# A change to a kernel

A Trainium2 kernel in Tile for eight cores. Each change is traced through the code before it is run; then its result is given, and at the end why.

## The inputs

From the reference program:

~~~python
kernel_name = 'mk_audio_tower_d1_tok_audfeat1024_r4_acee5c'
~~~

The reference program's inputs, by name, type and shape, before any split over the cores:

~~~text
x: bfloat16 [128, 125, 256]
L0_tok_Wv: bfloat16 [256, 256]
L0_tok_bv: bfloat16 [256]
L0_tok_Wo: bfloat16 [256, 256]
L0_tok_bo: bfloat16 [256]
L0_tok_decay_w: bfloat16 [32]
L0_attn_log_dt: bfloat16 [256]
L0_attn_log_A_real: bfloat16 [256, 32]
L0_attn_A_imag: bfloat16 [256, 32]
L0_attn_C: bfloat16 [256, 32, 2]
L0_attn_D: bfloat16 [256]
L0_ffn_rW1: bfloat16 [256, 1024]
L0_ffn_rb1: bfloat16 [1024]
L0_ffn_rW2: bfloat16 [1024, 1024]
L0_ffn_rb2: bfloat16 [1024]
L0_ffn_rW3: bfloat16 [1024, 8]
L0_ffn_rb3: bfloat16 [8]
L0_ffn_eW1: bfloat16 [8, 256, 1024]
L0_ffn_eb1: bfloat16 [8, 1024]
L0_ffn_eW2: bfloat16 [8, 1024, 256]
L0_ffn_eb2: bfloat16 [8, 256]
~~~

## The kernel

This version passes the check below. Lines that stand in the diff are not repeated here, as marked.

~~~python
import math
from contextlib import ExitStack
import numpy as np
import concourse.bass as bass
from concourse import mybir
F32 = mybir.dt.float32
F16 = mybir.dt.float16
BF16 = mybir.dt.bfloat16
ALU = mybir.AluOpType
ACT = mybir.ActivationFunctionType
AX = mybir.AxisListType
T_IN = 125
T = 126
D = 256
NB = 16
E = 8
CAP = 19
H = 1024
GB = 4
NG = NB // GB
GT = GB * T
SL = E * CAP
MAGIC = 12582912.0
TWO_PI = 6.2831850
KSC = 512.0
def input_shard_spec():
    ax = ("core_a", "core_b", "hbm")
    return {
        "x": (ax, None, None),
        "L0_attn_log_dt": (ax,),
        "L0_attn_log_A_real": (ax, None),
        "L0_attn_A_imag": (ax, None),
        "L0_attn_C": (ax, None, None),
        "L0_attn_D": (ax,),
    }
def _consts():
    f = np.arange(T) + 0.5
    ang = 2 * np.pi * np.outer(np.arange(T), f) / (2 * T)
    fc, fs = np.cos(ang), -np.sin(ang)
    c16 = np.zeros((128, 2 * 128 + 4 * T), np.float16)
    c16[:, 0:128] = np.eye(128)
    c16[:T, 128:128 + T] = np.triu(np.ones((T, T)), 1)
    c16[:T, 256:] = np.concatenate([fc, fs, fc.T, fs.T], axis=1)
    cf = np.zeros((128, 32 + T), np.float32)
    cf[:, 0:19] = np.arange(CAP) - 1000.0
    cf[:, 19] = -0.5
    cf[:, 20] = math.pi / 2
    for q in range(4):
        cf[32 * q:32 * q + 32, 24 + q] = 1.0
    cf[:, 32:] = np.arange(T)
    sel = np.kron(np.eye(4), np.ones((1, 32)))
    return c16, cf, sel
def kernel(tc, ins, outs):
    nc = tc.nc
    out = outs[0]
    import ml_dtypes
    bf = ml_dtypes.bfloat16
    c16_np, cf_np, sel_np = _consts()
    c_f16 = nc.inline_tensor(c16_np, name="c_f16")
    c_bf = nc.inline_tensor(np.eye(128).astype(bf), name="c_bf")
    c_f = nc.inline_tensor(cf_np, name="c_f")
    c_s = nc.inline_tensor(sel_np.astype(bf), name="c_s")
    c_z = nc.inline_tensor(np.zeros((256,), bf), name="c_z")
    x = ins["x"]
    g_ = lambda k: ins["L0_" + k]
    V = nc.vector
    mult, add, sub = ALU.mult, ALU.add, ALU.subtract
    with (
        tc.sbuf_pool(name="cst", bufs=1) as cp,
        tc.sbuf_pool(name="wrk", bufs=2) as wp,
        tc.psum_pool(name="ps", bufs=1) as pp,
        tc.tile_pool(name="dr", bufs=1, space=bass.MemoryType.DRAM) as dp,
        ExitStack() as late_stack,
    ):
        ph_stack = ExitStack()
        ph = ph_stack.enter_context(tc.sbuf_pool(name="ph", bufs=1))
        def se_ps(shape, dt=F32, name="se"):
            return pp.tile(shape, dt, name=name, tag="se", bufs=4)
        def mm_ps(shape, dt=F32, name="mm"):
            return pp.tile(shape, dt, name=name, tag="mm", bufs=3)
        def tp_ps(shape, dt, name="tp"):
            return pp.tile(shape, dt, name=name, tag="tp", bufs=1)
        ld = nc.sync.dma_start
        la = ph.tile([128, 8], BF16, name="la")
        ai = ph.tile([128, 8], BF16, name="ai")
        cc_ = ph.tile([128, 8, 2], BF16, name="cc_")
        ldt = ph.tile([4, 8], BF16, name="ldt")
        sel = ph.tile([4, 128], BF16, name="sel")
        cfs = cp.tile([128, 32 + T], F32, name="cfs")
        wbuf = dp.tile([288], BF16, name="wbuf")
# ... lines 91 to 131 stand in the diff
        ld(brow[80:96], g_("ffn_eb2")[:, :].rearrange("e (m p) -> (e m) p", p=128))
# ... lines 133 to 149 stand in the diff
        cnt = [0]
        def S():
# ... lines 152 to 161 stand in the diff
        th_b, na_b, rr = bt("th_b"), bt("na_b"), bt("rr")
# ... lines 163 to 185 stand in the diff
        V.tensor_scalar(ee, em, 1.0, None, add)
        V.tensor_tensor(den, eA, eA, mult)
        V.tensor_tensor(t3, ai[:], ai[:], mult)
        V.tensor_tensor(den, den, t3, add)
        V.reciprocal(den, den)
        V.tensor_scalar(den, den, 2.0 * KSC, None, mult)
        V.tensor_tensor(cr, cc_[:, :, 0], den, mult)
        V.tensor_tensor(ci, cc_[:, :, 1], den, mult)
        V.tensor_tensor(t2, s1, s1, mult)
        V.tensor_tensor(t2, t2, ee, mult)
        V.scalar_tensor_tensor(zr, t2, -2.0, em, mult, add)
        V.tensor_tensor(zi, ee, sb_, mult)
        V.tensor_tensor(t1, zi, ai[:], mult)
        V.tensor_tensor(t2, zr, eA, mult)
        V.tensor_tensor(wr_, t1, t2, sub)
        V.tensor_tensor(t3, zi, eA, mult)
        V.tensor_tensor(t4, zr, ai[:], mult)
        V.scalar_tensor_tensor(wi_, t3, -1.0, t4, mult, sub)
        V.tensor_tensor(t1, cr, wr_, mult)
        V.tensor_tensor(t2, ci, wi_, mult)
        V.tensor_tensor(CR, t1, t2, sub)
        V.tensor_tensor(t3, cr, wi_, mult)
        V.tensor_tensor(t4, ci, wr_, mult)
        V.scalar_tensor_tensor(CI, t3, -1.0, t4, mult, sub)
        crb = ph.tile([128, 8, 4], F16, name="crb")
        cib = ph.tile([128, 8, 4], F16, name="cib")
# ... lines 212 to 273 stand in the diff
        def evac_relu(dst, src, bias):
            ev[0] += 1
            if ev[0] % 2:
                nc.scalar.activation(dst, src, ACT.Relu, bias=bias)
            else:
                nc.vector.tensor_scalar(dst, src, bias, 0.0, ALU.add, ALU.max)
        def evac_copy(dst, src):
            ev[0] += 1
            if ev[0] % 2:
                nc.scalar.copy(dst, src)
            else:
                nc.vector.tensor_copy(dst, src)
        def ln(src, norm_src, dst, nm):
            st = wp.tile([T, 2, 6], F32, name="st" + nm)
            mv = wp.tile([T, 2, 2], F32, name="mv" + nm)
            rs = wp.tile([T, 2], F32, name="rs" + nm)
            for i in range(2):
                V.bn_stats(st[:, i], src[:, i])
                V.bn_aggr(mv[:, i], st[:, i])
            G.tensor_scalar(rs[:], mv[:, :, 1], 1e-5, None, add)
            G.tensor_tensor(rs[:], rs[:], cfs[:T, 19:20].to_broadcast([T, 2]), ALU.pow)
            for i in range(2):
# ... lines 296 to 329 stand in the diff
            V.tensor_tensor(pa[:].rearrange("p a b d -> p (a b) d"), us_, ks[:, 0].unsqueeze(1).to_broadcast([T, 4, D]), mult)
# ... lines 331 to 352 stand in the diff
                ps = mm_ps([128, GT], name="l1")
# ... lines 354 to 365 stand in the diff
                for k in range(8):
                    nc.tensor.matmul(lp[:, i], lhsT=h2[:, k, i * T:(i + 1) * T], rhs=rw3[:, k], start=False, stop=(k == 7), skip_group_check=True)
            lg = wp.tile([T, GB, E], F32, name="lg")
            V.tensor_copy(lg[:], lp[:])
            m8 = wp.tile([T, GB, 8], F32, name="m8")
            for i in range(GB):
                V.max(m8[:, i], lg[:, i])
            mask = wp.tile([T, GB, E], F16, name="mask")
            V.tensor_tensor(mask[:], lg[:], m8[:, :, 1:2].to_broadcast([T, GB, E]), ALU.is_ge)
# ... lines 375 to 387 stand in the diff
            Gt = wp.tile([T, GB, E, CAP], F16, name="G")
# ... lines 389 to 439 stand in the diff
                for i in range(2):
# ... lines 441 to 447 stand in the diff
                        nc.tensor.matmul(op[:, i], lhsT=GTt[:, 2 * c + i, hf], rhs=es[:, i, hf].rearrange("p a d -> p (a d)"), start=(hf == 0), stop=(hf == 1))
                b0 = g * GB + 2 * c
                og = lt.tile([T, 2, D], BF16, name="og")
                V.tensor_tensor(og[:], op[:], h_sb[:, b0:b0 + 2], add)
                every = lt.tile([T, 8, 2 * D], BF16, name="every")
                with tc.collective(replica_groups=[list(range(8))], shared_outs=[every[:]], sems=1) as cc:
                    cc.remote_dma_broadcast_einops(
                        every[:], og[:].rearrange("p b d -> p (b d)"), remote_sem=cc.sems[0], repeat="R p f -> S p R f"
                    )
                    cc.wait_inc(cc.sems[0], 16, acquire=[every[:]])
                for r in range(8):
                    nc.sync.dma_start(
# ... lines 460 to 489 stand in the diff
~~~

## The check

Each version is built for the chip and then run in the instruction-level simulator with its race detector on. The run must end, and the outputs must be finite and agree with the reference within bounds. A version can fail by a data race, a semaphore race, a deadlock, NaN or inf, wrong values, a read of memory that it has not written, or a refusal by the build. The simulator fills memory that was never written with NaN and refuses most reads of bytes that still belong to an earlier tile. Tile gives a tile its slot at its first write; tiles of one tag take their slots in the order in which the code first writes them, while other ready work may be reordered; a deadlock over slots is found when the kernel is built.

## Change 1, to the kernel above

~~~diff
--- before.py
+++ after.py
@@ -91,41 +91,42 @@
         wb = wbuf[:]
         w_in = g_("tok_decay_w")
         flat = lambda k, off, dims: bass.AP(g_(k), off, dims)
-        nc.scalar.dma_start(ldt[:], flat("attn_log_dt", 0, [[1, 4], [4, 8]]))
-        nc.scalar.dma_start(la[:], flat("attn_log_A_real", 0, [[1, 128], [128, 8]]))
-        nc.scalar.dma_start(ai[:], flat("attn_A_imag", 0, [[1, 128], [128, 8]]))
-        nc.scalar.dma_start(cc_[:], flat("attn_C", 0, [[2, 128], [256, 8], [1, 2]]))
-        ld(sel[:], c_s[:, :])
-        ld(cfs[:], c_f[:, :])
         zs = c_z[0:125]
-        ld(bass.AP(wb.tensor, wb.offset, [[157, 2], [1, 125]]), bass.AP(zs.tensor, 0, [[125, 2], [1, 125]]))
-        ld(wbuf[125:157], w_in[:])
-        x_sb = ph.tile([T_IN, NB, D], BF16, name="x_sb")
-        ld(x_sb[:, 0:GB], x[0:GB].rearrange("b t d -> t b d"))
+        wo = ph.tile([128, 2, D], BF16, name="wo")
+        wv = ph.tile([128, 2, D], BF16, name="wv")
         idb = cp.tile([128, 128], BF16, name="idb")
-        ld(idb[:], c_bf[:, :])
-        wo = ph.tile([128, 2, D], BF16, name="wo")
-        ld(wo[:], g_("tok_Wo")[:, :].rearrange("(a p) k -> p a k", p=128))
-        wv = ph.tile([128, 2, D], BF16, name="wv")
-        ld(wv[:], g_("tok_Wv")[:, :].rearrange("(a p) d -> p a d", p=128))
         wt = cp.tile([T_IN, T], BF16, name="wt")
         wtr = ph.tile([T_IN, T], BF16, name="wtr")
-        nc.scalar.dma_start(wtr[:], bass.AP(wb.tensor, wb.offset + 32, [[1, T_IN], [1, T]]))
+        x_sb = ph.tile([T_IN, NB, D], BF16, name="x_sb")
         c16 = cp.tile([128, 256 + 4 * T], F16, name="c16")
-        ld(c16[:], c_f16[:, :])
         idh = c16[:, 0:128]
         ustr = c16[:, 128:256]
         dft = [c16[:T, 256 + i * T:256 + (i + 1) * T] for i in range(4)]
         rows = ph.tile([1, 640], BF16, name="rows")
-        ld(rows[:, 0:256], g_("tok_bo")[:].unsqueeze(0))
-        ld(rows[:, 256:288], g_("attn_D")[:].unsqueeze(0))
-        ld(rows[:, 512:544], w_in[:].unsqueeze(0))
-        ld(rows[:, 544:552], g_("ffn_rb3")[:].unsqueeze(0))
         bvc = ph.tile([128, 2], BF16, name="bvc")
-        ld(bvc[:], g_("tok_bv")[:].rearrange("(a p) -> p a", p=128))
+        brow = ph.tile([96, 128], BF16, name="brow")
+        nc.scalar.dma_start(ldt[:], flat("attn_log_dt", 0, [[1, 4], [4, 8]]))
+        ld(sel[:], c_s[:, :])
+        nc.scalar.dma_start(la[:], flat("attn_log_A_real", 0, [[1, 128], [128, 8]]))
+        ld(cfs[:], c_f[:, :])
+        nc.scalar.dma_start(ai[:], flat("attn_A_imag", 0, [[1, 128], [128, 8]]))
+        ld(bass.AP(wb.tensor, wb.offset, [[157, 2], [1, 125]]), bass.AP(zs.tensor, 0, [[125, 2], [1, 125]]))
+        ld(wbuf[125:157], w_in[:])
+        ld(idb[:], c_bf[:, :])
+        ld(wo[:], g_("tok_Wo")[:, :].rearrange("(a p) k -> p a k", p=128))
+        ld(wv[:], g_("tok_Wv")[:, :].rearrange("(a p) d -> p a d", p=128))
+        ld(x_sb[:, 0:GB], x[0:GB].rearrange("b t d -> t b d"))
+        nc.scalar.dma_start(wtr[:], bass.AP(wb.tensor, wb.offset + 32, [[1, T_IN], [1, T]]))
+        ld(cc_[:], flat("attn_C", 0, [[2, 128], [256, 8], [1, 2]]))
+        ld(c16[:], c_f16[:, :])
+        gl = nc.gpsimd.dma_start
+        gl(bvc[:], g_("tok_bv")[:].rearrange("(a p) -> p a", p=128))
+        gl(rows[:, 0:256], g_("tok_bo")[:].unsqueeze(0))
+        gl(rows[:, 512:544], w_in[:].unsqueeze(0))
+        gl(rows[:, 256:288], g_("attn_D")[:].unsqueeze(0))
         for g in range(1, NG):
             ld(x_sb[:, g * GB:(g + 1) * GB], x[g * GB:(g + 1) * GB].rearrange("b t d -> t b d"))
-        brow = ph.tile([96, 128], BF16, name="brow")
+        ld(rows[:, 544:552], g_("ffn_rb3")[:].unsqueeze(0))
         ld(brow[0:8], g_("ffn_rb1")[:].rearrange("(m p) -> m p", p=128))
         ld(brow[8:16], g_("ffn_rb2")[:].rearrange("(m p) -> m p", p=128))
         ld(brow[16:80], g_("ffn_eb1")[:, :].rearrange("e (m p) -> (e m) p", p=128))
@@ -133,17 +134,20 @@
         rw1 = cp.tile([128, 2, H], BF16, name="rw1")
         ld(rw1[:], g_("ffn_rW1")[:, :].rearrange("(k p) h -> p k h", p=128))
         rw2 = cp.tile([128, 8, H], BF16, name="rw2")
-        for k in range(8):
-            ld(rw2[:, k], g_("ffn_rW2")[k * 128:(k + 1) * 128, :])
         rw3 = cp.tile([128, 8, E], BF16, name="rw3")
-        ld(rw3[:], g_("ffn_rW3")[:, :].rearrange("(k p) e -> p k e", p=128))
         ew1 = cp.tile([128, E, 2, H], BF16, name="ew1")
         ew2 = cp.tile([128, E, 8, D], BF16, name="ew2")
-        for e in range(E):
-            ld(ew1[:, e], g_("ffn_eW1")[e].rearrange("(k p) h -> p k h", p=128))
-            ld(ew2[:, e], g_("ffn_eW2")[e].rearrange("(k p) d -> p k d", p=128))
+        def load_big():
+            V.tensor_copy(rw2[0:1, 0, 0:1], ksl[0:1, 0:1])
+            for k in range(8):
+                ld(rw2[:, k], g_("ffn_rW2")[k * 128:(k + 1) * 128, :])
+            ld(rw3[:], g_("ffn_rW3")[:, :].rearrange("(k p) e -> p k e", p=128))
+            for e in range(E):
+                ld(ew1[:, e], g_("ffn_eW1")[e].rearrange("(k p) h -> p k h", p=128))
+                ld(ew2[:, e], g_("ffn_eW2")[e].rearrange("(k p) d -> p k d", p=128))
         ones = cp.tile([1, 128], F16, name="ones")
         V.memset(ones[:], 1.0)
+        G = nc.gpsimd
         dtp = se_ps([128, 8], name="dtp")
         nc.tensor.matmul(dtp[:], lhsT=sel[:], rhs=ldt[:], start=True, stop=True)
         sp = ph.tile([128, 28, 8], F32, name="sp")
@@ -152,10 +156,10 @@
             cnt[0] += 1
             return sp[:, cnt[0] - 1]
         dt, eA, na, b, th, tau = S(), S(), S(), S(), S(), S()
+        nc.scalar.activation(dt, dtp[:], ACT.Exp)
         nc.scalar.activation(eA, la[:], ACT.Exp)
-        nc.scalar.activation(dt, dtp[:], ACT.Exp)
+        V.tensor_tensor(na, eA, dt, mult)
         V.scalar_tensor_tensor(th, ai[:], 1.0 / (2 * math.pi), dt, mult, mult)
-        V.tensor_tensor(na, eA, dt, mult)
         BIG = [128, 8, T]
         lg_ = cfs[:, 32:32 + T].unsqueeze(1).to_broadcast(BIG)
         bt = lambda nm, d=F32: ph.tile(BIG, d, name=nm)
@@ -163,23 +167,42 @@
         fr, ab = th_b, rr
         en, cs, sn = bt("en", F16), bt("cs", F16), bt("sn", F16)
         vr, vi = cs, sn
+        G.tensor_tensor(na_b[:], na.unsqueeze(2).to_broadcast(BIG), lg_, mult)
         V.tensor_tensor(th_b[:], th.unsqueeze(2).to_broadcast(BIG), lg_, mult)
-        nc.gpsimd.tensor_tensor(na_b[:], na.unsqueeze(2).to_broadcast(BIG), lg_, mult)
         nc.scalar.activation(tau, na, ACT.Tanh, scale=0.5)
+        fr1, s1, sb_ = S(), S(), S()
+        V.tensor_scalar(fr1, th, MAGIC, MAGIC, add, sub)
         V.tensor_scalar(rr[:], th_b[:], MAGIC, MAGIC, add, sub)
+        V.tensor_tensor(fr1, th, fr1, sub)
         V.tensor_tensor(fr[:], th_b[:], rr[:], sub)
+        woT = ph.tile([128, 2, D], BF16, name="woT")
+        wtp = tp_ps([128, 2, D], BF16)
+        for a in range(2):
+            for k in range(2):
+                nc.tensor.transpose(wtp[:, k, a * 128:(a + 1) * 128], wo[:, a, k * 128:(k + 1) * 128], idb[:])
+        nc.scalar.copy(woT[:], wtp[:])
         nc.scalar.activation(en[:], na_b[:], ACT.Exp, scale=-1.0)
         V.scalar_tensor_tensor(ab[:], fr[:], -1.0, fr[:], mult, ALU.max)
+        wr0 = wtr[:]
+        V.tensor_copy(wt[:], bass.AP(wr0.tensor, wr0.offset + T - 1, [list(wr0.ap[0]), [-1, T]]))
+        wcp = mm_ps([128, 2, D], name="wcp")
+        for dch in range(2):
+            for k in range(2):
+                nc.tensor.matmul(
+                    wcp[:, dch], lhsT=wv[:, k, dch * 128:(dch + 1) * 128], rhs=woT[:, k],
+                    start=(k == 0), stop=(k == 1),
+                )
+        wct = ph.tile([128, 2, D], F16, name="wct")
+        bcp = mm_ps([1, D], name="bcp")
+        for k in range(2):
+            nc.tensor.matmul(bcp[:], lhsT=bvc[:, k:k + 1], rhs=woT[:, k], start=(k == 0), stop=(k == 1))
         nc.scalar.activation(sn[:], fr[:], ACT.Sin, scale=TWO_PI)
-        nc.scalar.activation(cs[:], ab[:], ACT.Sin, scale=-TWO_PI, bias=cfs[:, 20:21])
-        fr1, s1, sb_ = S(), S(), S()
-        V.tensor_scalar(fr1, th, MAGIC, MAGIC, add, sub)
-        V.tensor_tensor(fr1, th, fr1, sub)
         nc.scalar.activation(s1, fr1, ACT.Sin, scale=TWO_PI / 2)
         nc.scalar.activation(sb_, fr1, ACT.Sin, scale=TWO_PI)
+        nc.scalar.activation(cs[:], ab[:], ACT.Sin, scale=-TWO_PI, bias=cfs[:, 20:21])
+        nc.scalar.copy(wct[:], wcp[:])
         em, ee, zr, zi, t1, t2, t3, t4, den = S(), S(), S(), S(), S(), S(), S(), S(), S()
         cr, ci, wr_, wi_, CR, CI = S(), S(), S(), S(), S(), S()
-        G = nc.gpsimd
         V.tensor_scalar(t1, tau, 1.0, None, add)
         V.reciprocal(t1, t1)
         V.scalar_tensor_tensor(em, tau, -2.0, t1, mult, mult)
@@ -212,62 +235,44 @@
         mq = cfs[:, 24:28].unsqueeze(1).to_broadcast([128, 8, 4])
         V.tensor_tensor(crb[:], CR.unsqueeze(2).to_broadcast([128, 8, 4]), mq, mult)
         V.tensor_tensor(cib[:], CI.unsqueeze(2).to_broadcast([128, 8, 4]), mq, mult)
-        V.tensor_tensor(vr[:], en[:], cs[:], mult)
-        V.tensor_tensor(vi[:], en[:], sn[:], mult)
-        ktp = se_ps([T, 32], name="ktp")
-        for hh in range(8):
-            o = ktp[:, 4 * hh:4 * hh + 4]
-            nc.tensor.matmul(o, lhsT=vr[:, hh], rhs=crb[:, hh], start=True, stop=False)
-            nc.tensor.matmul(o, lhsT=vi[:, hh], rhs=cib[:, hh], start=False, stop=True)
-        kts = ph.tile([T, 32], F16, name="kts")
-        V.tensor_scalar(kts[:], ktp[:], 1.0 / KSC, None, mult)
-        V.scalar_tensor_tensor(kts[0:1], ktp[0:1], 1.0 / KSC, rows[:, 256:288], mult, add)
-        khp = se_ps([T, 2, 32], name="khp")
-        for c in range(2):
-            nc.tensor.matmul(khp[:, c], lhsT=dft[c], rhs=kts[:], start=True, stop=True)
-        ksl = ph.tile([T, 64], F16, name="ksl")
-        V.tensor_scalar(ksl[:], khp[:].rearrange("p c h -> p (c h)"), 1.0 / T, None, mult)
-        ksa = ph.tile([T, 8, 64], F16, name="ksa")
-        with tc.collective(replica_groups=[list(range(8))], shared_outs=[ksa[:]], sems=1) as cc:
-            cc.remote_dma_broadcast_einops(ksa[:], ksl[:], remote_sem=cc.sems[0], repeat="R p f -> S p R f")
-            cc.wait_inc(cc.sems[0], 16, acquire=[ksa[:]])
-        ks = ph.tile([T, 2, D], F16, name="ks")
-        V.tensor_copy(ks[:].rearrange("p c (r h) -> p c r h", r=8), ksa[:].rearrange("p r (c h) -> p c r h", c=2))
-        wr0 = wtr[:]
-        V.tensor_copy(wt[:], bass.AP(wr0.tensor, wr0.offset + T - 1, [list(wr0.ap[0]), [-1, T]]))
-        woT = ph.tile([128, 2, D], BF16, name="woT")
-        wtp = tp_ps([128, 2, D], BF16)
-        for a in range(2):
-            for k in range(2):
-                nc.tensor.transpose(wtp[:, k, a * 128:(a + 1) * 128], wo[:, a, k * 128:(k + 1) * 128], idb[:])
-        nc.scalar.copy(woT[:], wtp[:])
-        wcp = mm_ps([128, 2, D], name="wcp")
-        for dch in range(2):
-            for k in range(2):
-                nc.tensor.matmul(
-                    wcp[:, dch], lhsT=wv[:, k, dch * 128:(dch + 1) * 128], rhs=woT[:, k],
-                    start=(k == 0), stop=(k == 1),
-                )
-        wct = ph.tile([128, 2, D], F16, name="wct")
-        nc.scalar.copy(wct[:], wcp[:])
-        bcp = mm_ps([1, D], name="bcp")
-        for k in range(2):
-            nc.tensor.matmul(bcp[:], lhsT=bvc[:, k:k + 1], rhs=woT[:, k], start=(k == 0), stop=(k == 1))
         sw = ph.tile([1, 1], F32, name="sw")
         V.tensor_reduce(sw[:], rows[:, 512:544], AX.X, add)
-        bc2 = ph.tile([1, 2, D], F16, name="bc2")
-        V.scalar_tensor_tensor(bc2[:, 0], bcp[:], sw[:], rows[:, 0:256], mult, add)
-        G.tensor_copy(bc2[:, 1], bc2[:, 0])
-        btp = tp_ps([128, 96], BF16)
-        nc.tensor.transpose(btp[:], brow[:], idb[:96, :96])
+        bc = ph.tile([1, D], F16, name="bc")
+        V.scalar_tensor_tensor(bc[:], bcp[:], sw[:], rows[:, 0:256], mult, add)
+        V.tensor_tensor(vi[:], en[:], sn[:], mult)
+        V.tensor_tensor(vr[:], en[:], cs[:], mult)
+        ksl = ph.tile([T, 64], F16, name="ksl")
+        ksa = ph.tile([T, 8, 64], F16, name="ksa")
+        ks = ph.tile([T, 2, D], F16, name="ks")
+        def k_spectrum():
+            ktp = mm_ps([T, 32], name="ktp")
+            for hh in range(8):
+                o = ktp[:, 4 * hh:4 * hh + 4]
+                nc.tensor.matmul(o, lhsT=vr[:, hh], rhs=crb[:, hh], start=True, stop=False)
+                nc.tensor.matmul(o, lhsT=vi[:, hh], rhs=cib[:, hh], start=False, stop=True)
+            kts = ph.tile([T, 32], F16, name="kts")
+            V.tensor_scalar(kts[:], ktp[:], 1.0 / KSC, None, mult)
+            V.scalar_tensor_tensor(kts[0:1], ktp[0:1], 1.0 / KSC, rows[:, 256:288], mult, add)
+            khp = mm_ps([T, 2, 32], name="khp")
+            for c in range(2):
+                nc.tensor.matmul(khp[:, c], lhsT=dft[c], rhs=kts[:], start=True, stop=True)
+            V.tensor_scalar(ksl[:], khp[:].rearrange("p c h -> p (c h)"), 1.0 / T, None, mult)
+            with tc.collective(replica_groups=[list(range(8))], shared_outs=[ksa[:]], sems=1) as cc:
+                cc.remote_dma_broadcast_einops(ksa[:], ksl[:], remote_sem=cc.sems[0], repeat="R p f -> S p R f")
+                cc.wait_inc(cc.sems[0], 16, acquire=[ksa[:]])
+        def ks_merge():
+            V.tensor_copy(ks[:].rearrange("p c (r h) -> p c r h", r=8), ksa[:].rearrange("p r (c h) -> p c r h", c=2))
         bia = cp.tile([128, 96], F32, name="bia")
-        nc.scalar.copy(bia[:], btp[:])
         nb1 = cp.tile([128, E, 8], F32, name="nb1")
-        G.tensor_scalar(nb1[:].rearrange("p e m -> p (e m)"), bia[:, 16:80], -1.0, None, mult)
         b1h = cp.tile([128, E, 8], F16, name="b1h")
-        G.tensor_copy(b1h[:].rearrange("p e m -> p (e m)"), bia[:, 16:80])
         rb3 = cp.tile([1, GB, E], F16, name="rb3")
-        V.tensor_copy(rb3[:], rows[:, 544:552].unsqueeze(1).to_broadcast([1, GB, E]))
+        def biases():
+            btp = tp_ps([128, 96], BF16)
+            nc.tensor.transpose(btp[:], brow[:], idb[:96, :96])
+            nc.scalar.copy(bia[:], btp[:])
+            G.tensor_scalar(nb1[:].rearrange("p e m -> p (e m)"), bia[:, 16:80], -1.0, None, mult)
+            G.tensor_copy(b1h[:].rearrange("p e m -> p (e m)"), bia[:, 16:80])
+            G.tensor_copy(rb3[:], rows[:, 544:552].unsqueeze(1).to_broadcast([1, GB, E]))
         h_sb = cp.tile([T, NB, D], F32, name="h_sb")
         usa = ph.tile([T, 8, 2, 2, D], F16, name="usa")
         ev = [0]
@@ -296,34 +301,35 @@
                 V.tensor_scalar(dst[:, i], norm_src[:, i], mv[:, i, 0:1], rs[:, i:i + 1], sub, mult)
         ztok = {}
         zTs = {}
-        def stage_a(c):
-            b0 = 2 * c
+        lt = None
+        def a1(c):
             sT = wp.tile([128, 2, 2, T], F16, name="sT")
             sps = se_ps([128, 2, 2, T], name="sps")
             for k in range(2):
                 for i in range(2):
-                    nc.tensor.matmul(sps[:, k, i], lhsT=x_sb[:, b0 + i, k * 128:(k + 1) * 128], rhs=wt[:], start=True, stop=True)
+                    nc.tensor.matmul(sps[:, k, i], lhsT=x_sb[:, 2 * c + i, k * 128:(k + 1) * 128], rhs=wt[:], start=True, stop=True)
             nc.scalar.copy(sT[:], sps[:])
+            return sT
+        def a2(c, sT):
             hp = se_ps([T, 2, D], name="hp")
-            nc.tensor.matmul(hp[:], lhsT=ones[:, :T], rhs=bc2[:], start=True, stop=False, skip_group_check=True)
             for i in range(2):
+                nc.tensor.matmul(hp[:, i], lhsT=ones[:, :T], rhs=bc[:], start=True, stop=False)
                 for k in range(2):
-                    nc.tensor.matmul(hp[:, i], lhsT=sT[:, k, i], rhs=wct[:, k], start=False, stop=(k == 1), skip_group_check=True)
-            hs = h_sb[:, b0:b0 + 2]
+                    nc.tensor.matmul(hp[:, i], lhsT=sT[:, k, i], rhs=wct[:, k], start=False, stop=(k == 1))
+            hs = h_sb[:, 2 * c:2 * c + 2]
             nc.scalar.copy(hs, hp[:])
             u = wp.tile([T, 2, D], F16, name="u")
             ln(hp, hs, u, "a")
+            return u
+        def a3(c, u):
             for q in range(2):
-                up = se_ps([T, 2, D], name="up")
+                up = mm_ps([T, 2, D], name="up")
                 nc.tensor.matmul(up[:], lhsT=dft[q], rhs=u[:], start=True, stop=True)
-                nc.scalar.copy(usa[:, c, q], up[:])
-        def stage_b(c):
-            b0 = 2 * c
-            g = c // 2
-            if c % 2 == 0:
-                ztok[g] = wp.tile([T, GB, D], F16, name="zt", bufs=4)
-                zTs[g] = wp.tile([128, 2, GT], F16, name="zT")
-            zt, zT = ztok[g], zTs[g]
+                if q:
+                    V.tensor_copy(usa[:, c, q], up[:])
+                else:
+                    nc.scalar.copy(usa[:, c, q], up[:])
+        def b1(c):
             us_ = usa[:, c].rearrange("p a b d -> p (a b) d")
             pa = ph.tile([T, 2, 2, D], F16, name="pa", bufs=2)
             pb = ph.tile([T, 2, 2, D], F16, name="pb", bufs=2)
@@ -331,22 +337,45 @@
             V.tensor_tensor(pb[:].rearrange("p a b d -> p (a b) d"), us_, ks[:, 1].unsqueeze(1).to_broadcast([T, 4, D]), mult)
             yr = ph.tile([T, 2, D], F16, name="yr", bufs=2)
             yi = ph.tile([T, 2, D], F16, name="yi", bufs=2)
+            G.tensor_tensor(yi[:], pa[:, 1], pb[:, 0], add)
             V.tensor_tensor(yr[:], pa[:, 0], pb[:, 1], sub)
-            G.tensor_tensor(yi[:], pa[:, 1], pb[:, 0], add)
+            return yr, yi
+        def b2(c, y):
+            g = c // 2
+            if c % 2 == 0:
+                ztok[g] = wp.tile([T, GB, D], F16, name="zt", bufs=4)
+                zTs[g] = wp.tile([128, 2, GT], F16, name="zT", bufs=3)
             yp = se_ps([T, 2, D], name="yp")
-            nc.tensor.matmul(yp[:], lhsT=dft[2], rhs=yr[:], start=True, stop=False)
-            nc.tensor.matmul(yp[:], lhsT=dft[3], rhs=yi[:], start=False, stop=True)
-            hs = h_sb[:, b0:b0 + 2]
+            nc.tensor.matmul(yp[:], lhsT=dft[2], rhs=y[0][:], start=True, stop=False)
+            nc.tensor.matmul(yp[:], lhsT=dft[3], rhs=y[1][:], start=False, stop=True)
+            hs = h_sb[:, 2 * c:2 * c + 2]
             V.tensor_tensor(hs, yp[:], hs, add)
             o = 2 * (c % 2)
-            ln(hs, hs, zt[:, o:o + 2], "b")
+            ln(hs, hs, ztok[g][:, o:o + 2], "b")
+        def b3(c):
+            g = c // 2
+            zt, zT = ztok[g], zTs[g]
+            o = 2 * (c % 2)
             tp = tp_ps([128, 2, 2, T], F16)
             for k in range(2):
                 for i in range(2):
                     nc.tensor.transpose(tp[:, k, i], zt[:, o + i, k * 128:(k + 1) * 128], idh[:T, :T])
             nc.scalar.copy(zT[:, :, o * T:(o + 2) * T], tp[:].rearrange("p k b t -> p k (b t)"))
-        rt = {}
-        def stage_r(g):
+        def gen_b(cs_):
+            ys = {}
+            n = len(cs_)
+            for j in range(n + 2):
+                if 0 <= j - 2 < n:
+                    b3(cs_[j - 2])
+                    yield
+                if j < n:
+                    ys[j] = b1(cs_[j])
+                    yield
+                if 0 <= j - 1 < n:
+                    b2(cs_[j - 1], ys[j - 1])
+                    yield
+        h2s = {}
+        def gen_r(g):
             zT = zTs[g]
             h1 = wp.tile([128, 8, GT], F16, name="h1", bufs=1)
             for m in range(8):
@@ -354,12 +383,23 @@
                 for k in range(2):
                     nc.tensor.matmul(ps[:], lhsT=rw1[:, k, m * 128:(m + 1) * 128], rhs=zT[:, k], start=(k == 0), stop=(k == 1))
                 evac_relu(h1[:, m], ps[:], bia[:, m:m + 1])
+                yield
             h2 = wp.tile([128, 8, GT], F16, name="h2", bufs=1)
+            h2s[g] = h2
             for m in range(8):
                 ps = mm_ps([128, GT], name="l2")
                 for k in range(8):
                     nc.tensor.matmul(ps[:], lhsT=rw2[:, k, m * 128:(m + 1) * 128], rhs=h1[:, k], start=(k == 0), stop=(k == 7))
-                evac_relu(h2[:, m], ps[:], bia[:, 8 + m:9 + m])
+                    if k in (1, 3, 5):
+                        yield
+                if g < 2:
+                    nc.scalar.activation(h2[:, m], ps[:], ACT.Relu, bias=bia[:, 8 + m:9 + m])
+                else:
+                    evac_relu(h2[:, m], ps[:], bia[:, 8 + m:9 + m])
+                yield
+        rt = {}
+        def gen_post(g):
+            h2 = h2s[g]
             lp = tp_ps([T, GB, E], F32, name="lp")
             nc.tensor.matmul(lp[:], lhsT=ones[:, :T], rhs=rb3[:], start=True, stop=False, skip_group_check=True)
             for i in range(GB):
@@ -375,13 +415,14 @@
             V.tensor_tensor(lg[:], lg[:], m8[:, :, 0:1].to_broadcast([T, GB, E]), ALU.subtract)
             ex = wp.tile([T, GB, E], F32, name="ex")
             nc.scalar.activation(ex[:], lg[:], ACT.Exp)
+            yield
+            pp_ = tp_ps([T, GB, E], F32, name="pos")
+            nc.tensor.matmul(pp_[:], lhsT=ustr[:T, :T], rhs=mask[:], start=True, stop=True)
             sm = wp.tile([T, GB], F32, name="smx")
             V.tensor_reduce(sm[:], ex[:], AX.X, ALU.add)
             V.reciprocal(sm[:], sm[:])
             gate = wp.tile([T, GB, E], F16, name="gate")
             V.tensor_tensor(gate[:], ex[:], sm[:].unsqueeze(2).to_broadcast([T, GB, E]), ALU.mult)
-            pp_ = tp_ps([T, GB, E], F32, name="pos")
-            nc.tensor.matmul(pp_[:], lhsT=ustr[:T, :T], rhs=mask[:], start=True, stop=True)
             pm = wp.tile([T, GB, E], F32, name="pm")
             V.scalar_tensor_tensor(pm[:], mask[:], -1000.0, pp_[:], ALU.mult, ALU.add)
             P = wp.tile([T, GB, E, CAP], F16, name="P")
@@ -389,51 +430,69 @@
             pmb = pm[:].rearrange("p b e -> p (b e)").unsqueeze(2).to_broadcast([T, GB * E, CAP])
             gtb = gate[:].rearrange("p b e -> p (b e)").unsqueeze(2).to_broadcast([T, GB * E, CAP])
             V.tensor_tensor(P[:].rearrange("p b e s -> p (b e) s"), pmb, cfs[:T, 0:19].unsqueeze(1).to_broadcast([T, GB * E, CAP]), ALU.is_equal)
-            nc.gpsimd.tensor_tensor(Gt[:].rearrange("p b e s -> p (b e) s"), P[:].rearrange("p b e s -> p (b e) s"), gtb, ALU.mult)
+            G.tensor_tensor(Gt[:].rearrange("p b e s -> p (b e) s"), P[:].rearrange("p b e s -> p (b e) s"), gtb, ALU.mult)
             rt[g] = (P, Gt)
-        def stage_e(g):
+            yield
+        xds, gts, eos = {}, {}, {}
+        def gen_head(g):
             P, Gt = rt[g]
-            xd = lt.tile([128, 2, E, GB, CAP], F16, name="xd")
+            xd = xds[g] = lt.tile([128, 2, E, GB, CAP], F16, name="xd")
             zt = ztok[g]
-            for k in range(2):
-                for c in range(2):
+            for c in range(2):
+                for k in range(2):
                     dpp = se_ps([128, 2, E, CAP], name="dpp")
                     for i in range(2):
                         b = 2 * c + i
                         nc.tensor.matmul(dpp[:, i], lhsT=zt[:, b, k * 128:(k + 1) * 128], rhs=P[:, b].rearrange("p e s -> p (e s)"), start=True, stop=True)
                     evac_copy(xd[:, k, :, 2 * c:2 * c + 2, :], dpp[:].rearrange("p b e s -> p e b s"))
-            GTt = lt.tile([76, GB, 2, T], F16, name="GT")
+                    yield
+            GTt = gts[g] = lt.tile([76, GB, 2, T], F16, name="GT")
             gp = tp_ps([76, GB, 2, T], F16)
             for i in range(GB):
                 for hf in range(2):
                     nc.tensor.transpose(gp[:, i, hf], Gt[:, i, 4 * hf:4 * hf + 4].rearrange("p e s -> p (e s)"), idh[:T, :T])
             evac_copy(GTt[:], gp[:])
-            eo = lt.tile([128, 2, GB, E, CAP], F16, name="eo")
-            NSL = GB * CAP
+            yield
+        NSL = GB * CAP
+        def gen_e(g):
+            xd = xds[g]
+            eo = eos[g] = lt.tile([128, 2, GB, E, CAP], F16, name="eo")
+            hids = {}
+            def l1(e, mh):
+                if mh == 0:
+                    hids[e] = lt.tile([128, 8, NSL], F16, name="hid", bufs=3)
+                hid = hids[e]
+                hps = mm_ps([128, 4, NSL], name="hps")
+                for m4 in range(4):
+                    m = mh * 4 + m4
+                    for k in range(2):
+                        nc.tensor.matmul(hps[:, m4], lhsT=ew1[:, e, k, m * 128:(m + 1) * 128], rhs=xd[:, k, e].rearrange("p b s -> p (b s)"), start=(k == 0), stop=(k == 1))
+                if mh == 0:
+                    V.tensor_tensor(hid[:, 0:4], hps[:], nb1[:, e, 0:4].unsqueeze(2).to_broadcast([128, 4, NSL]), ALU.max)
+                else:
+                    for m4 in range(4):
+                        m = 4 + m4
+                        nc.scalar.activation(hid[:, m], hps[:, m4], ACT.Relu, bias=bia[:, 16 + e * 8 + m:17 + e * 8 + m])
+            def l2(e, dch):
+                hid = hids[e]
+                eps_ = se_ps([128, GB, CAP], name="eps")
+                for k in range(8):
+                    nc.tensor.matmul(eps_[:].rearrange("p b s -> p (b s)"), lhsT=ew2[:, e, k, dch * 128:(dch + 1) * 128], rhs=hid[:, k], start=(k == 0), stop=(k == 7))
+                V.tensor_scalar(eo[:, dch, :, e], eps_[:], ec[:, e, dch:dch + 1], None, ALU.add)
+            l1(0, 0)
+            yield
+            l1(0, 1)
+            yield
             for e in range(E):
-                hid = lt.tile([128, 8, NSL], F16, name="hid")
-                for mh in range(2):
-                    hps = se_ps([128, 4, NSL], name="hps")
-                    for m4 in range(4):
-                        m = mh * 4 + m4
-                        for k in range(2):
-                            nc.tensor.matmul(hps[:, m4], lhsT=ew1[:, e, k, m * 128:(m + 1) * 128], rhs=xd[:, k, e].rearrange("p b s -> p (b s)"), start=(k == 0), stop=(k == 1))
-                    if mh == 0:
-                        V.tensor_tensor(hid[:, 0:4], hps[:], nb1[:, e, 0:4].unsqueeze(2).to_broadcast([128, 4, NSL]), ALU.max)
-                    else:
-                        for m4 in range(4):
-                            m = 4 + m4
-                            nc.scalar.activation(hid[:, m], hps[:, m4], ACT.Relu, bias=bia[:, 16 + e * 8 + m:17 + e * 8 + m])
-                eps_ = se_ps([128, 2, GB, CAP], name="eps")
-                for dch in range(2):
-                    for k in range(8):
-                        nc.tensor.matmul(eps_[:, dch].rearrange("p b s -> p (b s)"), lhsT=ew2[:, e, k, dch * 128:(dch + 1) * 128], rhs=hid[:, k], start=(k == 0), stop=(k == 7))
-                for dch in range(2):
-                    bcol = ec[:, e, dch:dch + 1]
-                    if dch:
-                        nc.scalar.activation(eo[:, dch, :, e], eps_[:, dch], ACT.Identity, bias=bcol)
-                    else:
-                        V.tensor_scalar(eo[:, dch, :, e], eps_[:, dch], bcol, None, ALU.add)
+                for q in range(2):
+                    if e + 1 < E:
+                        l1(e + 1, q)
+                        yield
+                for q in range(2):
+                    l2(e, q)
+                    yield
+        def gen_tail(g):
+            eo, GTt = eos[g], gts[g]
             for c in range(2):
                 et = tp_ps([76, 2, 2, 2, 128], F16)
                 es = lt.tile([76, 2, 2, 2, 128], F16, name="es")
@@ -441,7 +500,9 @@
                     for hf in range(2):
                         for dch in range(2):
                             nc.tensor.transpose(et[:, i, hf, dch], eo[:, dch, 2 * c + i, 4 * hf:4 * hf + 4].rearrange("p e s -> p (e s)"), idh[:])
-                evac_copy(es[:], et[:])
+                nc.scalar.copy(es[:, 0], et[:, 0])
+                V.tensor_copy(es[:, 1], et[:, 1])
+                yield
                 op = se_ps([T, 2, D], name="op")
                 for i in range(2):
                     for hf in range(2):
@@ -460,30 +521,70 @@
                         out[r * NB + b0:r * NB + b0 + 2].rearrange("b t d -> t b d"),
                         every[:, r].rearrange("p (b d) -> p b d", b=2),
                     )
-        def stage_init_e():
+                yield
+        ec = cp.tile([128, E, 2], F32, name="ec")
+        def gen_init_e():
             ecp = se_ps([128, E, 2], name="ecp")
             for e in range(E):
                 for dch in range(2):
                     for k in range(4):
                         nc.tensor.matmul(ecp[:, e, dch:dch + 1], lhsT=ew2[:, e, k, dch * 128:(dch + 1) * 128], rhs=b1h[:, e, k:k + 1], start=(k == 0), stop=(k == 3))
             V.tensor_tensor(ec[:].rearrange("p e d -> p (e d)"), ecp[:].rearrange("p e d -> p (e d)"), bia[:, 80:96], add)
-        ec = cp.tile([128, E, 2], F32, name="ec")
-        for c in range(8):
-            stage_a(c)
-        stage_b(0)
-        stage_b(1)
-        stage_r(0)
-        stage_b(2)
-        stage_b(3)
-        stage_r(1)
-        for c in range(4, 8):
-            stage_b(c)
-        ph_stack.close()
-        lt = late_stack.enter_context(tc.sbuf_pool(name="late", bufs=2, reuse_waits="tile"))
-        stage_init_e()
-        stage_e(0)
-        stage_r(2)
-        stage_e(1)
-        stage_r(3)
-        stage_e(2)
-        stage_e(3)
+            yield
+        def gen_swap():
+            nonlocal lt
+            ph_stack.close()
+            lt = late_stack.enter_context(tc.sbuf_pool(name="late", bufs=2, reuse_waits="tile"))
+            yield
+        def seq(*fs):
+            for f in fs:
+                yield from f()
+        def weave(main, bg, every, first=0):
+            for n, _ in enumerate(main):
+                if bg is not None and n >= first and (n - first) % every == 0:
+                    next(bg, None)
+        def drain(bg):
+            for _ in bg:
+                pass
+        sT_, u_ = {}, {}
+        for j in range(8 + 3):
+            if j < 8:
+                sT_[j] = a1(j)
+            if j == 1:
+                k_spectrum()
+                load_big()
+            if 0 <= j - 3 < 8:
+                a3(j - 3, u_.pop(j - 3))
+            if 0 <= j - 1 < 8:
+                u_[j - 1] = a2(j - 1, sT_.pop(j - 1))
+            if j == 6:
+                biases()
+            if j == 8:
+                ks_merge()
+        bb = gen_b(list(range(8)))
+        for _ in range(3 * 2 + 1):
+            next(bb)
+        weave(gen_r(0), bb, 4, 2)
+        b_rest = bb
+        bb = seq(lambda: b_rest, lambda: gen_post(0), gen_init_e, gen_swap, lambda: gen_head(0))
+        weave(gen_r(1), bb, 2)
+        drain(bb)
+        bb = gen_post(1)
+        weave(gen_e(0), bb, 8, 2)
+        drain(bb)
+        bb = seq(lambda: gen_tail(0), lambda: gen_head(1))
+        weave(gen_r(2), bb, 4, 2)
+        drain(bb)
+        bb = gen_post(2)
+        weave(gen_e(1), bb, 8, 2)
+        drain(bb)
+        bb = seq(lambda: gen_tail(1), lambda: gen_head(2))
+        weave(gen_r(3), bb, 4, 2)
+        drain(bb)
+        bb = seq(lambda: gen_post(3), lambda: gen_head(3))
+        weave(gen_e(2), bb, 4, 2)
+        drain(bb)
+        bb = gen_tail(2)
+        weave(gen_e(3), bb, 4, 2)
+        drain(bb)
+        drain(gen_tail(3))
~~~

### Trace

1. The diff, in order.
 - Loads: constants and weights are reordered. `cc_` moves to the sync queue; `bvc` and three pieces of `rows` move to gpsimd.
 - `load_big()` moves the loads of `rw2`, `rw3`, `ew1` and `ew2` later in code, behind a one-element copy from `ksl`.
 - Setup math is reordered: `woT`, `wcp` and `bcp` come earlier, and `bc2` becomes `bc` [1,256].
 - `k_spectrum`, `ks_merge` and `biases` become functions; `ktp` and `khp` move from tag se to mm.
 - `stage_a` splits into a1/a2/a3, with `up` on mm and `usa` evacuated by two engines.
 - `stage_b` becomes b1/b2/b3 under `gen_b`; `zT` goes from 2 to 3 bufs.
 - `gen_r`, `gen_post`, `gen_head`, `gen_e`, `gen_tail`, `gen_init_e` and `gen_swap` are woven. `hps` moves to mm, `hid` gets 3 bufs, `eps` is split in two, and `es` is evacuated in halves.

2. Loads. `wtr` reads `wbuf` at offset 32. Both `wbuf` writes, `[[157, 2], [1, 125]]` and `wbuf[125:157]`, still precede it in code, covering 0..281; the read reaches 32+124+125=281. The four `rows` pieces are 0:256, 256:288, 512:544 and 544:552; each consumer reads exactly one. `bvc` has a plain load and its dtype is unchanged, so the gpsimd queue is legal. No byte loses its writer.

3. `V.tensor_copy(rw2[0:1, 0, 0:1], ksl[0:1, 0:1])`: is `ksl` written by then? At j=1 `k_spectrum()` precedes `load_big()`. The DMA to `rw2[:, 0]` then overwrites that element, a tracked write-after-write. Could the sync queue wait on itself? `ksl` needs `cc_`, `c16`, `sel`, `cfs` (sync, earlier), `ldt`, `la`, `ai` (scalar, earlier) and `rows` (gpsimd). None comes after the gate, so there is no cycle. `rw2` is first used in `gen_r(0)`, `ew2` in `gen_init_e`.

4. Names. `G` is set before its first use in `na_b`; `idb` and `bvc` exist before the transposes and `bcp`. `S()` is called 6+3+9+6=24 times against 28 columns. `ec` is created before `gen_init_e` runs. `lt = None` sits in the kernel scope, and `nonlocal lt` in `gen_swap` rebinds it before `gen_head(0)`. GpSimd operands (`na_b`, `yi`, `rb3`, `nb1`, `Gt` among them) are all in SBUF.

5. `hp` in a2. Each i opens with `rhs=bc[:], start=True, stop=False`, then k=0,1 with stop at 1. Both halves share one 2 KiB bank. Does the start of i=1 destroy i=0? The Trainium skill's PSUM page says the first matmul of a group clears the bits of the whole bank, not the data. Group i=0 has already stopped when i=1 starts, so its sums stand. `bc` [1,256] matches `hp[:, i]`.

6. `nc.scalar.copy(es[:, 0], et[:, 0])` and `V.tensor_copy(es[:, 1], et[:, 1])`: `et` is 1024 f16 = 2048 B, one bank, with two reading engines. The same PSUM page counts two reads of one bank and quadrant as a collision. Tile orders same-bank pairs of two engines within one tensor, so they are serialized. The `up` evacuations use separate tiles, hence separate banks.

7. PSUM slots: se 4 + mm 3 + tp 1 = 8 banks. `wcp` and `bcp` are both read before `ktp`. `l2` holds one mm tile across yields; every background generator uses only se and tp. `gen_post` reads `lp` before its yield and `pos` after, so tp is empty at each new first write.

8. a-loop slots. At j, `sT[j]` needs `sT[j-2]`, read by a2(j-2) at trip j-1. `u[j-1]` needs `u[j-3]`, read by a3(j-3) earlier in the same trip. At j=10 only a3(7) runs. `ks_merge` at j=8 precedes b1(0).

9. `gen_b` has 24 steps. Seven run first, ending with b3(1), so `zT[0]` is complete for `gen_r(0)`. `gen_r` yields 8+8·4=40 times; `weave(..., 4, 2)` fires at n=2,6,...,38, ten times, reaching step 17, b1(6). b3(3) was step 13, so `zT[1]` is ready for `gen_r(1)`. `zT[3]` is first written by b3(6), after `gen_r(0)` has read `zT[0]`; three slots suffice. `pa`, `pb`, `yr` and `yi` have two slots, and b2(j) comes before b1(j+2).

10. `h2` has `bufs=1`. During `gen_r(1)` background steps fall at n=0,2,4,...; seven `gen_b` steps remain (n=0..12), so `gen_post(0)` starts at n=14. `gen_r(1)` writes `h2[:, 0]` just before n=11. Thus the second `h2` is first written, in code order, ahead of the last reads of the first. Is that a deadlock? The blocked activation needs the `lp` matmuls of `gen_post(0)`. Those need the old `h2`, `rw3`, `rb3` and the tp slot after b3(7). b3(6) and b3(7) need se, tp, `zt` and `zT[3]`, none depending on the new `h2`. `l2` for m=0,1,2 may fill the three mm slots, but `gen_post` and `gen_b` take no mm. Other ready work may pass the blocked write, so the dependence graph has no cycle. It rests on that reordering, which leaves some risk.

11. Later `h2` tiles: `gen_post(1)` is drained before `gen_r(2)`, `gen_post(2)` before `gen_r(3)`. `P` and `G` (2): the third is written after `gen_head(0)`, the fourth after `gen_head(2)`. `xd`, `GT` and `eo` (2) are similarly spaced; at most two `hid` tiles of three are live.

12. SBUF space, in bytes per partition with 32-byte padding.
 - cst: 640+256+256+1536+4096+16384+128+32768+32768+256+384+256+128+64+16384+64 = 106368.
 - wrk: ln tiles 512, sT and u 4096, zt 8192, zT 6048, h1 and h2 16128, small routing tiles 1344, P and G 4864: 41184.
 - ph: small inputs 384, wo and wv 2048, wtr 256, x_sb 8192, rows 1280, bvc and brow 288, sp 896, three f32 big tiles 12096, three f16 6048, woT and wct 2048, crb and cib 128, sw and bc 544, ksl/ksa/ks/kts 2240, usa 16384, pa and pb 8192, yr and yi 4096: 65120.
 - Total 212672, against about 212,800.

 It fits by about 150 B. The third `zT` slot adds 2016 and `bc` gives back 512. The SBUF page calls the limit approximate, so this closes only narrowly. The late pool is about 40 KB and replaces ph.

13. Pool swap. `gen_swap` follows `b_rest`, `gen_post(0)` and `gen_init_e` in the `seq`, so every `pa`, `yr`, `usa` and `ks` access is emitted before `ph_stack.close()`. `reuse_waits="tile"` is unchanged. The collectives keep their form, each with its own `sems=1`, `wait_inc(..., 16)` and acquire.

14. Expert math. `max(hps, -b1)` still covers m 0..3, and `ec` sums k 0..3 of `b1h`. `l2(e, q)` runs after both halves of `l1(e)`, and adds `ec` for both dch. The values are the same.

15. Weighing. No fault is established. The riskiest new access is the first write of the second `h2`, ahead in code of the first one's reads; it closes because `lp = tp_ps(...)` and what precedes it need nothing from the new `h2`. Second is the narrow space margin. The forecast is a pass; a build-time deadlock, then a refusal for space, are the likeliest ways to be wrong.

Verdict before the run: it passes the check (chance of passing: 66 in 100).

### Result

The version passed the check.

## Why change 1 passed

A near version read memory that it had not written, or went out of bounds:

~~~text
concourse.bass_interp.WorkerFailure: Worker process crashed during simulation: 2 (exit code 1), 3 (exit code 1), 5 (exit code 1), 6 (exit code 1), 8 (exit code 1)
Worker 2 raised RuntimeError: Attempt to read data for sbuf tensor zT_593 (id: 101) accessed memory that's partially uninitialized
(The other workers' errors are in this exception's `raised`, and on stderr.)
~~~

From that version to this one:

~~~diff
--- before.py
+++ after.py
@@ -366,4 +366,7 @@
             n = len(cs_)
             for j in range(n + 2):
+                if 0 <= j - 2 < n:
+                    b3(cs_[j - 2])
+                    yield
                 if j < n:
                     ys[j] = b1(cs_[j])
@@ -371,7 +374,4 @@
                 if 0 <= j - 1 < n:
                     b2(cs_[j - 1], ys[j - 1])
-                    yield
-                if 0 <= j - 2 < n:
-                    b3(cs_[j - 2])
                     yield
         h2s = {}
@@ -565,5 +565,5 @@
         for _ in range(3 * 2 + 1):
             next(bb)
-        weave(gen_r(0), bb, 6, 2)
+        weave(gen_r(0), bb, 4, 2)
         b_rest = bb
         bb = seq(lambda: b_rest, lambda: gen_post(0), gen_init_e, gen_swap, lambda: gen_head(0))
~~~

The easiest place to break was `zT[0]`. `gen_r(0)` reads all of it in `rhs=zT[:, k]`, while `b3(0)` and `b3(1)` each fill only half, through `zT[:, :, o * T:(o + 2) * T]`. Seven `next(bb)` calls come first. In the passing order the steps are b1(0); b1(1), b2(0); b3(0), b1(2), b2(1); b3(1). The seventh is `b3(1)`, so both halves are written.

In the near version `b3` came last in each trip. Its seventh step was `b1(3)`, and `b3(1)` was ninth. With `weave(gen_r(0), bb, 6, 2)` the eighth step ran at n=2 and the ninth at n=8, after all eight first-layer tiles had been emitted reading `zT[0]`. That matches "zT_593 ... partially uninitialized". The message does not say which group's `zT`; `zT[0]` is likely, being met first.

`zT[1]` was also short there: seven firings reach step 14, and `b3(3)` was step 15. Moving `b3` puts it at step 13, enough even at 6; the step of 4 reaches 17. Either edit alone was not run.

The deciding rule comes from the code and the message: a generator's reads must be emitted after the writes that fill them.

On a chip. No chip run of this version is shown, and a pass in the simulator leaves that open.

The trace in hindsight. The forecast was right. Step 9 decided it: it counted seven steps "ending with b3(1)", then step 17 after ten firings against `b3(3)` at 13, which are the very counts the near version misses.

The counts in steps 9 and 10 and the sum of 212672 bytes in step 12 recompute the same.

The result settles two open doubts for the build: step 10's blocked second `h2` gave no deadlock, and step 12's narrow room was enough. Both had leaned on a guess: step 10 on reordering by the scheduler, step 12 on 32-byte padding and an approximate limit.

To carry over. When stages become generators advanced by fixed counts, number the yields and check that every step filling part of a tile comes before the first emitted read of the whole tile, for each group.
